# A change to a kernel

A Trainium2 kernel in raw Bass. Each change is traced through the code before it is run; then its result is given, and at the end why.

## The inputs

From the reference program:

~~~python
kernel_name = 'mk_sandwich_d1_jaxref_r8_4d51bd'
~~~

The reference program's inputs, by name, type and shape:

~~~text
L0_attn_x: float32 [4, 512, 128]
L0_attn_Wq: float32 [128, 128]
L0_attn_Wk: float32 [128, 128]
L0_attn_Wv: float32 [128, 128]
L0_attn_Wo: float32 [128, 128]
L0_ffn_w_ln1: float32 [128]
L0_ffn_Wq: float32 [128, 1024]
L0_ffn_Wkva: float32 [128, 48]
L0_ffn_Wkvb: float32 [16, 512]
L0_ffn_Wo: float32 [1024, 128]
L0_ffn_w_ln2: float32 [128]
L0_ffn_Wgate: float32 [128, 8]
L0_ffn_expert_bias: float32 [8]
L0_ffn_Wg: float32 [8, 128, 64]
L0_ffn_Wu: float32 [8, 128, 64]
L0_ffn_Wd: float32 [8, 64, 128]
L0_ffn_sWg: float32 [1, 128, 64]
L0_ffn_sWu: float32 [1, 128, 64]
L0_ffn_sWd: float32 [1, 64, 128]
~~~

## The kernel

This version passes the check below. Parts that the changes do not touch are left out, as marked.

~~~python
from contextlib import ExitStack
import concourse.bass as bass
from concourse import mybir
F32 = mybir.dt.float32
F32R = mybir.dt.float32r
BF16 = mybir.dt.bfloat16
ALU = mybir.AluOpType
ACT = mybir.ActivationFunctionType
AX = mybir.AxisListType
P = 128
B, T, C = 4, 512, 128
NT = T // P
H = 16
G, HG = 4, 4
D1 = C // H
# ... lines 16 to 18 left out
E, I = 8, 64
EPS = 1e-5
MROW = 96
TWO_ONES = 1.0 + 0x3F80 / 2.0 ** 23
# ... lines 23 to 33 left out
    hh, k = 2 * (c // 5) + (c % 5) // 2, (c % 5) % 2
# ... lines 35 to 37 left out
LAYER = [PHASES[n // G][0] for n in range(NG)]
# ... lines 39 to 42 left out
def beside():
    def prep1(b, at):
        names = ("ln1", "ln1n", "x1T", "q1", "k1", "parts1", "parts1b", "store1")
        return [(*slot, name, b, 0) for slot, name in zip((*at[:4], at[3], *at[5:], at[-1]), names)]
    def row(b, *stages):
        out = []
        for (n, h), name, part in stages:
            out.append((n, h, name, b, part))
            if name in ("o1y", "lnb", "route"):
                out.append((*divmod(HG * n + h + 1, HG), name + "2", b, part))
        return out
    def experts(b, n, tight):
        k = 4 * n
        order = [("o2T", 0), ("o2y", 0), ("rms2", 0), ("x3T", 0), ("logit", 0), ("route", 0), ("shared", 0), ("pairA", 0),
                 ("pairA", 1), ("combT", 0), ("pairB", 0), ("pairA", 2), ("pairB", 1), ("pairA", 3), ("pairB", 2),
                 ("pairB", 3), ("y3", 0), ("fin", 0)]
        slots = ((1, 2, 4, 5, 6, 7, 7, 8, 9, 10, 11, 11, 12, 12, 13, 14, 14, 15) if tight else
                 (1, 2, 4, 5, 6, 7, 7, 8, 9, 10, 11, 12, 12, 13, 14, 14, 15, 17))
# ... lines 61 to 70 stand in the diff
    plan += [(1 + g, 0, "load1", 1, g) for g in range(G)]
    plan += [(part // HG, part % HG, "clear2", 0, part) for part in range(G + 1)]
    plan += prep1(2, ((1, 1), (1, 2), (1, 3), (2, 1), (2, 2), (2, 3), (3, 1)))
    plan += row(2, ((4, 3), "v1", 0), ((8, 2), "v1c", 0))
    plan += [(5 + g, 0, "load1", 2, g) for g in range(G)]
    plan += row(0, ((5, 0), "o1T", 0), ((5, 1), "o1y", 0), ((6, 0), "lna", 0), ((6, 2), "lna2", 0), ((7, 0), "lnb", 0),
                ((7, 1), "x2T", 0), ((7, 2), "kst", 0), ((7, 2), "latv", 0), ((7, 3), "qabs", 0), ((7, 3), "kst2", 0),
                ((8, 0), "qabs", 1), ((8, 0), "ropeA", 0), ((8, 0), "ropeA", 1), ((8, 1), "ropeB", 0), ((8, 2), "ropeB", 1),
                ((8, 2), "ropeA", 2), ((8, 2), "ropeA", 3), ((8, 3), "ropeB", 2), ((9, 0), "ropeB", 3), ((9, 1), "load2", 0), ((9, 3), "load2", 1), ((10, 2), "load2", 2),
                ((11, 2), "load2", 3))
    plan += prep1(3, ((9, 1), (9, 2), (9, 3), (10, 0), (10, 1), (10, 3), (11, 0)))
    plan += row(3, ((10, 2), "v1", 0), ((12, 2), "v1c", 0))
    plan += [(12, g, "load1", 3, g) for g in range(G)]
    plan += row(1, ((9, 1), "o1T", 0), ((9, 3), "o1y", 0), ((10, 2), "lna", 0), ((11, 0), "lna2", 0), ((11, 2), "lnb", 0),
                ((12, 0), "x2T", 0), ((12, 1), "kst", 0), ((12, 1), "latv", 0), ((12, 2), "qabs", 0),
                ((12, 3), "qabs", 1), ((12, 3), "kst2", 0), ((13, 0), "ropeA", 0), ((13, 0), "ropeA", 1), ((13, 1), "ropeB", 0), ((13, 2), "ropeB", 1),
                ((13, 2), "ropeA", 2), ((13, 2), "ropeA", 3), ((13, 3), "ropeB", 2), ((14, 0), "ropeB", 3), ((16, 3), "load2", 0), ((17, 0), "load2", 1),
                ((17, 1), "load2", 2), ((17, 2), "load2", 3))
    plan += row(2, ((13, 0), "o1T", 0), ((13, 1), "o1y", 0), ((14, 0), "lna", 0), ((14, 2), "lna2", 0), ((15, 0), "lnb", 0),
                ((15, 2), "x2T", 0), ((15, 3), "qabs", 0), ((16, 0), "qabs", 1), ((16, 1), "kst", 0),
                ((16, 2), "latv", 0), ((16, 2), "kst2", 0), ((17, 0), "ropeA", 0), ((17, 0), "ropeA", 1), ((17, 1), "ropeB", 0), ((17, 2), "ropeB", 1),
                ((17, 2), "ropeA", 2), ((17, 2), "ropeA", 3), ((17, 3), "ropeB", 2), ((18, 0), "ropeB", 3), ((21, 0), "load2", 0), ((22, 0), "load2", 1),
                ((23, 0), "load2", 2), ((24, 0), "load2", 3))
    plan += row(0, ((20, 0), "experts_in", 0))
    plan += row(0, ((18, 1), "o2T", 0), ((18, 2), "o2y", 0), ((19, 0), "rms2", 0), ((20, 1), "x3T", 0), ((20, 2), "logit", 0),
# ... lines 96 to 98 left out
    plan += row(3, ((21, 0), "o1T", 0), ((21, 1), "o1y", 0), ((21, 3), "lna", 0), ((22, 1), "lna2", 0), ((22, 3), "lnb", 0),
                ((23, 0), "x2T", 0), ((23, 1), "qabs", 0), ((23, 2), "qabs", 1), ((23, 2), "ropeA", 0), ((23, 2), "ropeA", 1), ((23, 3), "ropeB", 0), ((24, 0), "ropeB", 1),
                ((24, 0), "ropeA", 2), ((24, 0), "ropeA", 3), ((24, 1), "ropeB", 2),
                ((24, 1), "kst", 0), ((24, 2), "latv", 0), ((24, 2), "kst2", 0), ((24, 3), "ropeB", 3), ((25, 0), "load2", 0), ((26, 0), "load2", 1),
                ((27, 0), "load2", 2), ((28, 0), "load2", 3))
    plan += experts(1, 25, False)
    two = experts(2, 29, True)
    plan += [e for e in two if e[2] not in ("y3", "fin")]
    plan += row(3, ((33, 1), "o2T", 0), ((33, 1), "o2y", 0)) + row(2, ((33, 1), "y3", 0))
    plan += row(3, ((33, 1), "rms2", 0), ((33, 1), "x3T", 0), ((33, 1), "logit", 0)) + row(2, ((33, 1), "fin", 0))
    plan += [(33, 2, name, 3, part) for name, part in (
# ... lines 110 to 112 left out
    return sorted(plan, key=lambda e: (e[0], e[1]))
BESIDE = beside()
LAST = max(e[0] for e in BESIDE)
TAKES = {"turnmax": (1, 0, 0, 0), "x1T": (1, 0, 0, 0), "q1": (2, 0, 1, 0), "k1": (0, 0, 1, 0), "v1": (1, 0, 0, 0), "wprod": (2, 0, 0, 0),
         "wturn": (1, 0, 0, 0), "ln1": (0, 1, 0, 0), "ln1n": (0, 0, 0, 1), "o1T": (1, 0, 0, 0), "o1y": (1, 0, 0, 0), "o1y2": (0, 1, 0, 0),
         "lna2": (0, 1, 0, 0), "lnb": (0, 0, 0, 1), "x2T": (1, 0, 0, 0), "kst": (2, 0, 1, 0),
         "latv": (1, 0, 0, 0), "qabs": (1, 0, 0, 0), "ropeA": (2, 0, 1, 0), "ropeA2": (0, 0, 1, 0), "o2T": (2, 0, 0, 0), "o2y": (1, 1, 0, 0),
# ... lines 120 to 123 left out
for _, _, _stage, _b, _part in BESIDE:
    BANK0[_stage, _b, _part], NORM0[_stage, _b], JOB0[_stage, _b, _part], TILE0[_stage, _b] = _n
    if _stage in ("x1T", "x2T", "x3T"):
# ... lines 127 to 130 left out
for _u in range(_n[0]):
    _k = _u - BANK0["o2T", B - 1, 0]
    BANK.append(4 if _u == BANK0["y3", B - 1, 0] else 6 + _u % 2 if _k < 0 else (6, 7, 0, 1, 2, 3)[_k % 6])
# ... lines 134 to 137 left out
for _, _, _stage, _b, _part in BESIDE:
# ... lines 139 to 142 left out
for _, _, _stage, _b, _part in BESIDE:
    if _stage in ("qabs", "ropeB"):
        QTILE[_stage, _b, _part] = len(QTILE)
SCALE_OF, TURN_ORDER, _k = {}, {}, 0
for _, _, _stage, _b, _ in BESIDE:
    if _stage in ("ln1", "o1y2", "lna2", "o2y", "y3"):
        _k += 1
        SCALE_OF[{"ln1": "ln1n", "o1y2": "lna", "lna2": "lnb", "o2y": "rms2", "y3": "fin"}[_stage], _b] = _k
        _k += _stage == "lna2"
    if _stage in ("ln1n", "lnb", "rms2"):
        TURN_ORDER[_stage, _b] = len(TURN_ORDER)
ONT_AFTER, _k = {}, 0
for _, _, _stage, _b, _ in BESIDE:
# ... lines 156 to 158 left out
def block_program(nc, x, wqkv, wo1, wkva, wq_nope, wq_rope, wkvb, wo2, ln1w, ln2w, wgate, gbias, wgu, wgu_s, wd,
                  wd_s, ident, masks, rope1, ropek, ropeq, rank, expert_rows, out):
    with ExitStack() as ctx:
        def sb(name, shape, dt=F32):
            return ctx.enter_context(nc.sbuf_tensor(name, shape, dt))
        def sem(name):
            return ctx.enter_context(nc.semaphore(name))
        wqkv_sb = sb("wqkv_sb", [P, 3, C])
# ... lines 167 to 178 left out
        maskb = sb("maskb", [P, 2, P], BF16)
        rope1_sb = sb("rope1_sb", [P, 2, T])
# ... lines 181 to 184 left out
        half = sb("half", [P, NT])
        xs = [sb(f"x{b}", [P, NT, C]) for b in range(B)]
# ... lines 187 to 189 left out
        mv = [sb(f"mv{k}", [P, NT, 2]) for k in range(4)]
        ve = [sb(f"ve{k}", [P, NT]) for k in range(4)]
        rstd = [sb(f"rstd{k}", [P, NT]) for k in range(4)]
        nmean = [sb(f"nmean{k}", [P, NT]) if k != 2 else None for k in range(4)]
# ... lines 194 to 200 left out
        QS1 = sb("QS1", [P, H, T], BF16)
        KS1 = sb("KS1", [P, H, T], BF16)
        V1 = sb("V1", [P, NT, H, 32])
        QC = sb("QC", [P, 2, 2, T], F32R)
        QS2 = sb("QS2", [P, H, T], F32R)
# ... lines 206 to 208 left out
        NM = sb("NM", [P, NT, H])
# ... lines 210 to 213 left out
        PG = sb("PG", [P, 2, UNITS, T])
        OT = sb("OT", [P, T])
        rec = sb("rec", [P, NT, HG])
        ON1 = sb("ON1", [P, NT, H * D1])
# ... lines 218 to 222 left out
        masks_sb = PG[:, 0, 8, 0:2 * P].rearrange("p (a b) -> p a b", a=2)
        erow_sb = pa_flat[:, 8 * T:9 * T].rearrange("p (a b) -> p a b", a=4)
        wkvb_sb = pa_flat[:, 9 * T:9 * T + H * LAT].rearrange("p (g h r) -> p g h r", g=G, h=HG)
        wco_t = pa_flat[:, 9 * T + H * LAT:9 * T + 2 * H * LAT].rearrange("p (a b) -> p a b", a=2)
# ... lines 227 to 230 left out
        k_flat = KS1[:].rearrange("p a t -> p (a t)").bitcast(F32)
# ... lines 232 to 244 left out
        hres = [sb("hres0", [P, NT, C])[:], room1[:, 3 * T:4 * T].rearrange("p (t c) -> p t c", t=NT),
                room1[:, 2 * T:3 * T].rearrange("p (t c) -> p t c", t=NT),
                k_flat[:, T:2 * T].rearrange("p (t c) -> p t c", t=NT)]
        scr_1 = nc.dram_tensor("scr_1", [B, 5, 2, P, T], BF16, kind="Internal")
        scr_2 = nc.dram_tensor("scr_2", [B, 6, 2, P, T], F32, kind="Internal")
        ps = ctx.enter_context(nc.psum_tensor("ps", [P, 8, T], F32))
# ... lines 251 to 256 stand in the diff
        score_fill, fill_read = sem("score_fill"), sem("fill_read")
        rec_ready = sem("rec_ready")
        m_step, m_copied = sem("m_step"), sem("m_copied")
        m_stacked = [sem(f"m_stacked{g}") for g in range(G)]
        st_ready, exp_done = sem("st_ready"), sem("exp_done")
        causal = sem("causal")
        pv, ot_ready, o_turned, on_ready = sem("pv"), sem("ot_ready"), sem("o_turned"), sem("on_ready")
        bank_full = sem("bank_full")
        bank_read = [sem(f"bank_read{k}") for k in range(8)]
        y_normed, yc_normed, hres_ready, scale_ready = sem("y_normed"), sem("yc_normed"), sem("hres_ready"), sem("scale_ready")
        var_ready, xn_ready, x1_ready = sem("var_ready"), sem("xn_ready"), sem("x1_ready")
        xT1_ready, xT2_ready, xT3_ready = sem("xT1_ready"), sem("xT2_ready"), sem("xT3_ready")
        terms_ready, whole_ready = sem("terms_ready"), [sem("whole_ready0"), sem("whole_ready1")]
        job_done = [sem("job_done0"), sem("job_done1")]
        high1, middle1, rest1, low1 = ([sem(f"{name}{k}") for k in range(2)] for name in ("high1", "middle1", "rest1", "low1"))
        blocks_zero = sem("blocks_zero")
        stored1 = sem("stored1")
        stack1_in = [sem(f"stack1_in{g}") for g in range(G)]
        vc_ready, v1_ready, v2_ready = sem("vc_ready"), sem("v1_ready"), sem("v2_ready")
        k_high, k_low = sem("k_high"), sem("k_low")
        ont_ready, y_ready = sem("ont_ready"), sem("y_ready")
        q_high, q_low = sem("q_high"), sem("q_low")
        q_stored = [sem("q_stored0"), sem("q_stored1")]
        stack2_in = [sem(f"stack2_in{g}") for g in range(G)]
        gate_in, gate_exp, comb_ready, ct_high, ct_low = (sem("gate_in"), sem("gate_exp"), sem("comb_ready"),
                                                          sem("ct_high"), sem("ct_low"))
        tanh_ready, gated, h_ready = sem("tanh_ready"), sem("gated"), sem("h_ready")
# ... lines 284 to 291 stand in the diff
                 (wgate_sb[:], wgate[:]), (gbias_sb[:], gbias[:]), (rank_sb[:], rank[:]))
        BLOCK_LOADS = []
        for h in range(HG):
            rows, heads = slice(NOPE * h, NOPE * h + NOPE), slice(G * h, G * h + G)
# ... lines 296 to 302 stand in the diff
            return bank_read[BANK[u]], USE[u] + 1
        def joined(j):
            return whole_ready[j % 2], j // 2 + 1
        def stream(engine_main, stages):
            for n in range(-3, LAST + 1):
                for hh in range(HG):
                    if n >= -2:
                        engine_main(n, hh)
                    for m, h, stage, b, part in BESIDE:
                        if (m, h) == (n, hh) and stage in stages:
                            stages[stage](b, part)
        block = ctx.enter_context(nc.Block())
        @block.sync
        def _(sp):
            x_seq = x.rearrange("(b n p) c -> b p n c", b=B, p=P)
            out_seq = out.rearrange("(b n p) c -> b p n c", b=B, p=P)
# ... lines 319 to 326 stand in the diff
                g = m % G
                sp.wait_ge(m_copied, m + 1)
                if LAYER[m] == 1:
                    sp.dma_start(QS1[MROW:MROW + 3, HG * g:HG * g + HG, :],
                                 MP[:, m % 2, 0:T // 2].bitcast(BF16)).then_inc(m_stacked[g], 16)
# ... lines 332 to 341 stand in the diff
                        sp.wait_ge(ready[k], b + 1)
                    for copy in ((a, 3 + a) if a < 2 else (a,)):
                        sp.dma_start(scr_1[b, copy].rearrange("k p t -> p k t"), halves[:, a]).then_inc(stored1, 16)
# ... lines 345 to 351 stand in the diff
                heads = slice(HG * g, HG * g + HG)
                first = 10 * b * P + HG * g
                rows = [[2 * H * T, 3 * D1], [0, 3], [1, HG * T]]
                sp.dma_start(QS1[0:72, heads, :], bass.AP(scr_1, first * T, rows)).then_inc(stack1_in[g], 16)
                rows = [[2 * H * T, 3 * D1], [2 * P * T, 3], [1, HG * T]]
                sp.dma_start(KS1[0:72, heads, :], bass.AP(scr_1, (first + H) * T, rows)).then_inc(stack1_in[g], 16)
            def store2(stage):
                def _(b, part):
                    c = QTILE[stage, b, part]
                    sp.wait_ge(q_low, c + 1)
                    tile = part if stage == "qabs" else 2 + part
                    sp.dma_start(scr_2[b, tile].rearrange("a p t -> p a t"), QC[:, c % 2, :, :].bitcast(F32))\
                      .then_inc(q_stored[c % 2], 16)
                return _
            def load2(b, g):
                pair = 2 * (g // 2)
                tiles = [QTILE["qabs", b, 0], QTILE["qabs", b, 1], QTILE["ropeB", b, pair], QTILE["ropeB", b, pair + 1]]
                for k in range(2):
                    sp.wait_ge(q_stored[k], 16 * max([c // 2 + 1 for c in tiles if c % 2 == k] + [1]))
                if b == 0:
                    sp.wait_ge(cleared, LAYER2)
                else:
                    sp.wait_ge(st_ready, UNITS * (first_group(2, b - 1) + g + 1))
                heads = slice(HG * g, HG * g + HG)
                for a in range(2):
                    for t in range(2):
                        sp.dma_start(QS2[DK2 * a + 8 * t:DK2 * a + 8 * t + 8, heads, :].bitcast(F32),
                                     scr_2[b, t, a].rearrange("(r h) t -> r h t", h=H)[:, heads, :])\
                          .then_inc(stack2_in[g], 16)
                    for odd in range(2):
                        rows = scr_2[b, 2 + pair + odd, a, 64 * (g % 2):64 * (g % 2) + 64]
                        sp.dma_start(QS2[DK2 * a + LAT + odd:DK2 * a + DK2:2, heads, :].bitcast(F32),
                                     rows.rearrange("(h i) t -> i h t", h=HG)).then_inc(stack2_in[g], 16)
            def experts_in(b, _):
                sp.wait_ge(st_ready, UNITS * (first_group(1, B - 1) + G))
                for dst, src in LATE_LOADS:
                    sp.dma_start(dst, src).then_inc(loaded_late, 16)
# ... lines 389 to 395 stand in the diff
        def _(pe):
            def products(dst, n, h, i, k):
                if LAYER[n] == 1:
                    pe.matmul(dst, QS1[0:MROW, h, P * i:P * i + P], KS1[0:MROW, h, 0:P * k], start=True, stop=False)
                else:
                    pe.matmul(dst, QS2[0:MROW, h, P * i:P * i + P], K1[0:MROW, SEQ[n] % 2, 0:P * k], start=True,
                              stop=False)
                return pe.matmul(dst[:, P * (k - 1):P * k], identb[:], maskb[:, 0, :], start=False, stop=True)
# ... lines 404 to 416 left out
            def scores_t1(dst, h, j):
                q0 = P * j
                return pe.matmul(dst, KS1[:, h, q0:q0 + P], QS1[:, h, q0:T], start=True, stop=True)
# ... lines 420 to 469 left out
            def main(n, hh):
                if hh == 0 and n + 2 < NG:
                    m = n + 2
                    if m == 0:
                        pe.wait_ge(consts_ready, CONSTS)
# ... lines 475 to 492 left out
            def turnmax(n, _):
                pe.wait_ge(m_step, MSTEPS[n + 1])
                dst = bank(BANK0["turnmax", n, 0])
# ... lines 496 to 503 left out
            def turn_tile(stage):
                def _(b, part):
                    u = BANK0[stage, b, part]
                    if u == 0:
                        pe.wait_ge(loaded_first, ALL_FIRST)
                    pe.wait_ge(xn_ready, TURN_OF.index(u) + 1)
                    dst = bank(u)
                    for t in range(NT):
                        mm = pe.transpose(dst[:, P * t:P * t + P], xn[:, t, :], ident_sb[:])
                    mm.then_inc(bank_full, 1)
                return _
            def project(u, w, xT, rows=P):
# ... lines 516 to 522 stand in the diff
                    project(BANK0["q1", b, 0] + k, wuv_sb[:, k, :], xT1)
            def v1(b, _):
                dst = bank(BANK0["v1", b, 0])
                for t in range(NT):
                    mm = pe.matmul(dst[:, P * t:P * t + P], xT1[:, P * t:P * t + P], wqkv_sb[:, 2, :], start=True, stop=True)
                mm.then_inc(bank_full, 1)
            def wprod(b, _):
                u = BANK0["wprod", 0, 0]
                pe.wait_ge(loaded, ALL_LOADED)
                for k, w in enumerate((wqn_sb, wo2_sb)):
                    dst = bank(u + k)
                    for g in range(G):
                        mm = pe.matmul(dst[:, 0:H * LAT].rearrange("c (h g r) -> c g h r", h=HG, g=G)[:, g], w[:, g, :],
                                       wkvb_sb[:, g], start=True, stop=True)
                    mm.then_inc(bank_full, 1)
            def wturn(b, _):
                u = BANK0["wturn", 0, 0]
# ... lines 540 to 571 left out
            def qabs(b, part):
                pe.wait_ge(xT2_ready, b + 1)
                project(BANK0["qabs", b, part], wabs_sb[:, part, :], xT2[:])
# ... lines 575 to 631 left out
            stream(main, dict(
                y3part=y3part, turnmax=turnmax, x1T=turn_tile("x1T"), q1=q1, v1=v1, wprod=wprod, wturn=wturn, o1T=o1T,
                o1y=outputs("o1y", lambda b: ONT_AFTER["o1T", b], [wo1_sb[:]]), x2T=turn_tile("x2T"), kst=kst, latv=latv,
                qabs=qabs, ropeA=ropeA, o2T=o2T,
# ... lines 636 to 638 left out
        def _(act):
            act.wait_ge(blocks_zero, 1)
            for dst, src in BLOCK_LOADS:
                act.dma_start(dst, src).then_inc(loaded, 16)
            def main(n, hh):
                if 0 <= n < NG:
                    u = n * UNITS + 5 * (hh // 2) + 2 * (hh % 2)
                    scale = (D1 if LAYER[n] == 1 else D2) ** -0.5
                    if hh == 0 and n >= 2:
                        act.wait_ge(pv, n - 1)
                    if n <= 1 and hh == 0:
                        act.wait_ge(consts_ready, WCO if n else CONSTS)
                    for k in range(2 + hh % 2):
                        act.wait_ge(st_ready, u + k + 1)
                        act.activation(PG[:, n % 2, unit_place(LAYER[n], (u + k) % UNITS), :], ps[:, ST0 + (u + k) % 3, :],
                                       ACT.Exp, scale=scale).then_inc(exp_done, 1)
# ... lines 655 to 662 left out
            def turnmax(m, _):
                if m >= 2:
                    act.wait_ge(m_stacked[(m - 2) % G], 16 * ((m - 2) // G + 1))
                src = full(BANK0["turnmax", m, 0])
# ... lines 667 to 669 left out
                else:
                    act.activation(MP[0:2 * HG, m % 2, :], src[0:2 * HG, :], ACT.Copy).then_inc(m_copied, 1)
                act.wait_ge(m_copied, m + 1)
                act.sem_inc(bank_read[bank_of(BANK0["turnmax", m, 0])], 1)
            def take(stage, dst, ready, scale=1.0):
                def _(b, part):
                    src = full(BANK0[stage, b, part])
                    act.activation(dst, src, ACT.Copy, scale=scale).then_inc(ready, 1)
                    act.wait_ge(ready, b + 1)
                    act.sem_inc(bank_read[bank_of(BANK0[stage, b, part])], 1)
                return _
            def parts1(b, _):
# ... lines 682 to 687 left out
            def parts1b(b, _):
# ... lines 689 to 692 left out
            def v1(b, _):
                src = full(BANK0["v1", b, 0])
                if b:
                    act.wait_ge(v1_ready, b)
                act.activation(vc[:].rearrange("p t c -> p (t c)"), src, ACT.Copy).then_inc(vc_ready, 1)
                act.wait_ge(vc_ready, b + 1)
                act.sem_inc(bank_read[bank_of(BANK0["v1", b, 0])], 1)
            def turned(stage):
                def _(b, part):
                    for a in range(TAKES[stage][0]):
                        u = BANK0[stage, b, 0] + a
                        src = full(u)
                        act.activation(ONT[:, a, :], src, ACT.Copy).then_inc(ont_ready, 1)
                        act.wait_ge(ont_ready, ONT_AFTER[stage, b] - TAKES[stage][0] + a + 1)
                        act.sem_inc(bank_read[bank_of(u)], 1)
# ... lines 708 to 716 left out
            def latv(b, _):
                src = full(BANK0["latv", b, 0])
# ... lines 719 to 722 left out
                act.activation(V2[:, b % 2, :, 0:LAT], src[:, 0:NT * LAT].rearrange("p (t r) -> p t r", t=NT), ACT.Copy)\
                   .then_inc(v2_ready, 1)
                act.wait_ge(v2_ready, b + 1)
                act.sem_inc(bank_read[bank_of(BANK0["latv", b, 0])], 1)
# ... lines 727 to 729 left out
            def qabs(b, part):
                c = QTILE["qabs", b, part]
                src = full(BANK0["qabs", b, part])
                slot_sent(c)
                act.activation(QC[:, c % 2, 0, :], src, ACT.Copy).then_inc(q_high, 1)
            def ropeB(b, part):
                c, j = QTILE["ropeB", b, part], JOB0["ropeA", b, part]
# ... lines 737 to 742 left out
            def o1y(b, _):
                u = BANK0["o1y", b, 0]
                src = full(u)
                if b:
                    act.wait_ge(x1_ready, b)
                act.activation(y_b[:].rearrange("p t c -> p (t c)"), src, ACT.Copy).then_inc(y_ready, 1)
                act.wait_ge(y_ready, b + 1)
                act.sem_inc(bank_read[bank_of(u)], 1)
            def affine(dst, src, scales, adds):
                for t in range(NT):
                    last = act.activation(dst[:, t, :], src[:, t, :], ACT.Identity, scale=scales[:, t:t + 1],
# ... lines 754 to 759 left out
            def ln1n(b, _):
                if b == 0:
                    return
                act.wait_ge(scale_ready, SCALE_OF["ln1n", b])
                tile_free("ln1n", b)
                affine(xn, xs[b], rstd[0], nmean[0]).then_inc(xn_ready, 1)
            def lna(b, _):
                act.wait_ge(scale_ready, SCALE_OF["lna", b])
                affine(y_b, y_b, rstd[1], nmean[1]).then_inc(y_normed, 1)
            def lnb(b, _):
                act.wait_ge(scale_ready, SCALE_OF["lnb", b] + 1)
                tile_free("lnb", b)
                affine(xn, xs[b], rstd_xn, nmean_xn).then_inc(xn_ready, 1)
            def lnb2(b, _):
                if b == 2:
                    act.wait_ge(stored1, STORED1 * B)
                affine(hres[b], xs[b], rstd[1], nmean[1]).then_inc(hres_ready, 1)
            def rms2(b, _):
                act.wait_ge(scale_ready, SCALE_OF["rms2", b])
                tile_free("rms2", b)
                affine(xn, hres[b], rstd[2], None).then_inc(xn_ready, 1)
            def fin(b, _):
                act.wait_ge(scale_ready, SCALE_OF["fin", b])
                affine(y_c, y_c, rstd[3], nmean[3]).then_inc(yc_normed, 1)
            def combT(b, _):
                src = full(BANK0["combT", b, 0])
                act.activation(CT[0:E, :], src[0:E, :], ACT.Copy).then_inc(ct_high, 1)
            def tanh(stage):
                def _(b, part):
                    k = 5 * b + (0 if stage == "shared" else part + 1)
                    rows = I if stage == "shared" else P
                    src = full(BANK0[stage, b, part])
                    if k >= 2:
                        act.wait_ge(gated, k - 1)
                    act.activation(sg[0:rows, k % 2, :], src[0:rows, :], ACT.Tanh, scale=0.5).then_inc(tanh_ready, 1)
                return _
            stream(main, dict(
                turnmax=turnmax, x1T=take("x1T", xT1, xT1_ready), v1=v1, parts1=parts1, parts1b=parts1b,
                o1T=turned("o1T"), o1y=o1y, ln1n=ln1n, lna=lna, lnb=lnb, lnb2=lnb2, rms2=rms2, fin=fin,
                x2T=take("x2T", xT2[:], xT2_ready, ln1w_sb[:]), kst2=kst2, latv=latv, qabs=qabs, ropeB=ropeB,
                o2T=turned("o2T"), x3T=take("x3T", xT3, xT3_ready, ln2w_sb[:]), logit=logit, combT=combT,
                shared=tanh("shared"), pairA=tanh("pairA")))
        @block.gpsimd
        def _(pool):
            steps = [0]
            def step(ins):
                steps[0] += 1
# ... lines 807 to 813 stand in the diff
                    power(chain)
# ... lines 815 to 823 stand in the diff
            def lna2(b, _):
                scale("lna2", 1)(b, 0)
                k = SCALE_OF["lnb", b]
                pool.wait_ge(scale_ready, k)
                step(pool.tensor_tensor(sq[:], mv[1][:, :, 1], rstd[1][:], ALU.mult))
                step(pool.tensor_tensor(sq[:], sq[:], rstd[1][:], ALU.mult))
                step(pool.tensor_scalar(sq[:], sq[:], EPS, None, ALU.add))
                step(pool.tensor_tensor(sq[:], sq[:], half[:], ALU.pow))
                if b:
                    pool.wait_ge(xn_ready, TURN_ORDER["lnb", b - 1] + 1)
                pool.tensor_tensor(rstd_xn[:], rstd[1][:], sq[:], ALU.mult)
                pool.tensor_tensor(nmean_xn[:], nmean[1][:], sq[:], ALU.mult).then_inc(scale_ready, 1)
            def fin(b, _):
                pool.wait_ge(yc_normed, b + 1)
                pool.tensor_tensor(xs[b][:], xs[b][:], y_c, ALU.add).then_inc(out_ready, 1)
# ... lines 839 to 841 left out
            def clear2(_, part):
                if part < G:
                    clear(pool.memset(QS2[64:P, HG * part:HG * part + HG].bitcast(F32), 0.0), V1_ONES + 1 + part)
                else:
# ... lines 846 to 850 left out
                    clear(pool.memset(K1[MROW:P].bitcast(F32), 1.0), n + 5)
            def join_terms(stage, ops):
                def _(b, part):
                    j = JOB0[stage, b, part]
                    if stage == "k1" and b == 0:
                        return
                    pool.wait_ge(terms_ready, j + 1)
                    pool.tensor_tensor(whole[:, j % 2, :], terms[:, j % 2, 0, :], terms[:, j % 2, 1, :], ops[part % 2])\
                        .then_inc(whole_ready[j % 2], 1)
                return _
            def parts1(b, _):
                for k, stage in enumerate(("q1", "k1")):
# ... lines 863 to 866 left out
                    pool.tensor_tensor(terms[:, j, 0, :], whole[:, j, :], halves[:, 0, k, :], ALU.subtract).then_inc(rest1[k], 1)
            def parts1b(b, _):
                for k, stage in enumerate(("q1", "k1")):
# ... lines 870 to 873 left out
                    pool.tensor_tensor(halves[:, 2, k, :], terms[:, j, 0, :], halves[:, 1, k, :], ALU.subtract).then_inc(low1[k], 1)
                    pool.wait_ge(low1[k], b + 1)
                    pool.sem_inc(job_done[j], 1)
            def v1c(b, _):
# ... lines 878 to 880 left out
                pool.tensor_copy(V1[:, :, :, 0:D1], vc[:].rearrange("p t (h d) -> p t h d", h=H)).then_inc(v1_ready, 1)
            def ropeB(b, part):
                c, j = QTILE["ropeB", b, part], JOB0["ropeA", b, part] % 2
# ... lines 884 to 886 left out
                pool.tensor_tensor(QC[:, c % 2, 1, :], whole[:, j, :], QC[:, c % 2, 0, :].bitcast(F32), ALU.subtract)\
                    .then_inc(q_low, 1)
                pool.wait_ge(q_low, c + 1)
                pool.sem_inc(job_done[j], 1)
# ... lines 891 to 905 left out
            def main(n, hh):
                if hh == 0 and 1 <= n <= NG and LAYER[n - 1] == 1:
                    causal_blocks1(n - 1)
                if hh == 2 and 0 <= n < NG and LAYER[n] == 2:
                    causal_blocks2(n)
            clear(pool.memset(half[:], -0.5), HALF)
# ... lines 912 to 918 stand in the diff
        @block.vector
        def _(dve):
            steps = [0]
            def step(ins):
                steps[0] += 1
                ins.then_inc(dve_step, 1)
                dve.wait_ge(dve_step, steps[0])
            def moments(src, chain):
                for t in range(NT):
                    last = dve.bn_stats(stats[:, t, :], src[:, t, :])
                step(last)
                for t in range(NT):
# ... lines 931 to 938 stand in the diff
            def reduce_fill(n, k, src, dst):
                dve.wait_ge(score_fill, n * FILLS + k + 1)
                dve.tensor_reduce(dst, src, AX.X, ALU.max, negate=True).then_inc(fill_read, 1)
            def maximum(n, hh, i):
                h = HG * (n % G) + hh
                k = 2 * hh + hh // 2 + i
                bank = ps[:, (n * FILLS + k) % 2, :]
                src, dst = ((bank, NM[:, 3, h:h + 1]), (bank[:, 0:3 * P], NM[:, 2, h:h + 1]),
                            (bank.rearrange("p (a k) -> p a k", a=2), NM[:, 1, h - 1:h + 1]),
                            (bank.rearrange("p (a k) -> p a k", a=4), NM[:, 0, h - hh:h + 1]))[i]
                reduce_fill(n, k, src, dst)
            def split_max(n, i):
                m = NM[:, :, HG * (n % G):HG * (n % G) + HG]
                if i == 0:
                    dve.wait_ge(fill_read, (n + 1) * FILLS)
                    if n:
                        dve.wait_ge(bank_full, BANK0["turnmax", n - 1, 0] + 1)
                elif MSTEPS[n] + i < MSTEPS[n + 1]:
                    dve.wait_ge(m_step, MSTEPS[n] + i)
                if LAYER[n] == 1:
                    if i == 0:
                        dve.tensor_copy(MB[:, :, 0, :], m).then_inc(m_step, 1)
                    elif i == 1:
                        dve.tensor_tensor(MRest[:], m, MB[:, :, 0, :], ALU.subtract).then_inc(m_step, 1)
                    elif i == 2:
                        dve.tensor_copy(MB[:, :, 1, :], MRest[:]).then_inc(m_step, 1)
                    else:
                        dve.tensor_tensor(MB[:, :, 2, :], MRest[:], MB[:, :, 1, :], ALU.subtract).then_inc(m_step, 1)
                elif i == 0:
                    dve.tensor_copy(MF[:, :, 0, :], m).then_inc(m_step, 1)
                elif i == 1:
                    dve.tensor_tensor(MF[:, :, 1, :], m, MF[:, :, 0, :].bitcast(F32), ALU.subtract).then_inc(m_step, 1)
            def divide(n, i):
                w, on = (D1, ON1) if LAYER[n] == 1 else (LAT, ON2)
# ... lines 973 to 981 left out
                if n == first_group(2, 0):
                    dve.wait_ge(stored1, STORED1 * B)
                dve.tensor_tensor(on[:].rearrange("p t (h d) -> p t h d", h=H)[:, :, HG * (n % G):HG * (n % G) + HG, :],
                                  bank[:, :, :, 0:w], rec[:].unsqueeze(3).to_broadcast([P, NT, HG, w]), ALU.mult)\
# ... lines 986 to 995 left out
            def ln1(b, _):
                if b == 0:
                    dve.wait_ge(x0_loaded, 16)
                else:
                    dve.wait_ge(x_loaded, 16 * (B - 1))
                moments(xs[b], 0)
                layer_var(0)
            def consts(b, _):
# ... lines 1004 to 1015 stand in the diff
                    if j >= 2:
                        dve.wait_ge(job_done[j % 2], j // 2)
                    for k in range(2):
                        src = full(u + k)
                        last = dve.tensor_tensor(terms[:, j % 2, k, :], src, table[:, k, :], ALU.mult)
                        last.then_inc(bank_read[bank_of(u + k)], 1)
                    dve.wait_ge(*was_read(u + 1))
                    dve.sem_inc(terms_ready, 1)
                return _
            def rotation_of_pair(u, j, second, table):
                if j >= 2:
                    dve.wait_ge(job_done[j % 2], j // 2)
                for k in range(2):
                    bank = u + (1 - k if second else k)
                    last = dve.tensor_tensor(terms[:, j % 2, k, :], full(bank), table[:, k, :], ALU.mult)
                    if second:
                        last.then_inc(bank_read[bank_of(bank)], 1)
                if second:
                    dve.wait_ge(*was_read(u))
                    dve.sem_inc(terms_ready, 1)
                else:
# ... lines 1037 to 1043 stand in the diff
                rotation_of_pair(BANK0["q1", b, 0], j, True, rope1_sb)
                if b == 0:
                    dve.tensor_tensor(whole[:, j % 2, :], terms[:, j % 2, 0, :], terms[:, j % 2, 1, :], ALU.subtract)\
                       .then_inc(whole_ready[j % 2], 1)
            def parts1(b, _):
                if b == 0:
                    j = JOB0["k1", 0, 0] % 2
                    dve.wait_ge(high1[1], 1)
                    dve.tensor_tensor(terms[:, j, 0, :], whole[:, j, :], halves[:, 0, 1, :], ALU.subtract).then_inc(rest1[1], 1)
            def parts1b(b, _):
                if b == 0:
                    j = JOB0["k1", 0, 0] % 2
                    dve.wait_ge(middle1[1], 1)
                    dve.tensor_tensor(halves[:, 2, 1, :], terms[:, j, 0, :], halves[:, 1, 1, :], ALU.subtract).then_inc(low1[1], 1)
                    dve.wait_ge(low1[1], 1)
                    dve.sem_inc(job_done[j], 1)
            def ln1n(b, _):
                if b == 0:
                    dve.wait_ge(scale_ready, SCALE_OF["ln1n", 0])
                    for t in range(NT):
                        last = dve.tensor_scalar(xn[:, t, :], xs[0][:, t, :], rstd[0][:, t:t + 1], nmean[0][:, t:t + 1],
                                                 ALU.mult, ALU.add)
# ... lines 1066 to 1068 left out
            def wprod(b, _):
                dve.wait_ge(loaded, ALL_LOADED)
                dve.tensor_copy(erow[:], erow_sb).then_inc(consts_ready, 1)
                u = BANK0["wprod", 0, 0]
                dve.tensor_copy(wabs_sb[:].rearrange("p a b -> p (a b)").rearrange("p (r h) -> p r h", h=H),
                                full(u)[:, 0:H * LAT].rearrange("p (h r) -> p r h", h=H)).then_inc(bank_read[bank_of(u)], 1)
                dve.tensor_copy(wco_t.rearrange("p a b -> p (a b)"), full(u + 1)[:, 0:H * LAT])\
                   .then_inc(bank_read[bank_of(u + 1)], 1)
            def wturn(b, _):
                u = BANK0["wturn", 0, 0]
                dve.tensor_copy(wco_sb[:].rearrange("p a b -> p (a b)"), full(u)[:, 0:2 * P]).then_inc(bank_read[bank_of(u)], 1)
                dve.wait_ge(*was_read(u))
                dve.sem_inc(consts_ready, 1)
# ... lines 1082 to 1087 left out
            def lna2(b, _):
                dve.wait_ge(x1_ready, b + 1)
                moments(xs[b], 1)
                layer_var(1)
            def kst2(b, _):
                j = JOB0["kst", b, 0]
                dve.wait_ge(k_high, b + 1)
                dve.tensor_tensor(K2[0:2 * DK2, b % 2, :], whole[0:2 * DK2, j % 2, :],
                                  K1[0:2 * DK2, b % 2, :].bitcast(F32), ALU.subtract).then_inc(k_low, 1)
                dve.wait_ge(k_low, b + 1)
                dve.sem_inc(job_done[j % 2], 1)
            def qabs(b, part):
                u, c = BANK0["qabs", b, part], QTILE["qabs", b, part]
# ... lines 1101 to 1103 left out
                dve.tensor_tensor(QC[:, c % 2, 1, :], full(u), QC[:, c % 2, 0, :].bitcast(F32), ALU.subtract)\
                   .then_inc(q_low, 1)
                dve.wait_ge(q_low, c + 1)
                dve.sem_inc(bank_read[bank_of(u)], 1)
            def o2y(b, _):
                u = BANK0["o2y", b, 0]
                dve.wait_ge(hres_ready, b + 1)
                dve.tensor_tensor(hres[b], hres[b], full(u).rearrange("p (t c) -> p t c", t=NT), ALU.add)\
# ... lines 1112 to 1114 left out
                step(dve.tensor_tensor(sums[:], mv[2][:, :, 0], mv[2][:, :, 0], ALU.mult))
                dve.scalar_tensor_tensor(out=ve[2][:], in0=sums[:], scalar=EPS, in1=mv[2][:, :, 1], op0=ALU.add,
                                         op1=ALU.add).then_inc(var_ready, 1)
            def wide(v):
                return v.unsqueeze(2).to_broadcast([P, NT, E])
            def logit(b, _):
                u = BANK0["logit", b, 0]
                dve.tensor_tensor(lg, full(u)[:, 0:NT * E].rearrange("p (t e) -> p t e", t=NT),
                                  gbias_sb[:].unsqueeze(1).to_broadcast([P, NT, E]), ALU.add).then_inc(bank_read[bank_of(u)], 1)
                dve.wait_ge(*was_read(u))
                step(dve.tensor_reduce(mx, lg, AX.X, ALU.max))
                dve.tensor_tensor(key, lg, wide(mx), ALU.subtract).then_inc(gate_in, 1)
# ... lines 1127 to 1136 left out
            def route2(b, _):
# ... lines 1138 to 1142 left out
                dve.tensor_tensor(comb, s2, wide(sums[:]), ALU.mult).then_inc(comb_ready, 1)
            def combT(b, _):
# ... lines 1145 to 1149 left out
                dve.sem_inc(bank_read[bank_of(u)], 1)
            def gate(stage):
                def _(b, part):
                    u = BANK0[stage, b, part]
                    k = 5 * b + (0 if stage == "shared" else part + 1)
                    rows, row = (I, 4) if stage == "shared" else (P, part)
# ... lines 1156 to 1158 left out
                    dve.scalar_tensor_tensor(out=gs[0:rows, :], in0=sg[0:rows, k % 2, :], scalar=1.0,
                                             in1=full(u)[0:rows, :], op0=ALU.add, op1=ALU.mult).then_inc(gated, 1)
                    dve.wait_ge(gated, k + 1)
                    dve.sem_inc(bank_read[bank_of(u)], 1)
# ... lines 1163 to 1165 left out
                    if stage == "shared":
                        dve.wait_ge(*was_read(u + 1))
                        dve.sem_inc(h_ready, 1)
                return _
            def pairB(b, part):
# ... lines 1171 to 1173 left out
                dve.tensor_tensor(HH[:, part, :], HH[:, part, :], full(u), ALU.mult).then_inc(h_ready, 1)
                dve.wait_ge(h_ready, 5 * b + part + 2)
                dve.sem_inc(bank_read[bank_of(u)], 1)
# ... lines 1177 to 1186 left out
            dve.memset(KS1[64:P].bitcast(F32), 0.0).then_inc(consts_ready, 1)
            stream(main, dict(
                ln1=ln1, ln1n=ln1n, parts1=parts1, parts1b=parts1b, consts=consts, q1=q1, k1=k1, wprod=wprod, wturn=wturn,
# ... lines 1190 to 1192 left out
def _constants(np):
# ... lines 1194 to 1203 left out
    rope1 = np.stack([cos1[d % half1], np.where(d < half1, -1, 1)[:, None].astype(np.float32) * sin1[d % half1]], axis=1)
    rope1 = np.repeat(rope1, H, axis=0)
# ... lines 1206 to 1217 left out
    return dict(ident=ident, masks=masks, rope1=rope1, ropek=ropek, ropeq=ropeq, rank=rank, expert_rows=rows)
def _layouts(np, w):
# ... lines 1220 to 1223 left out
    wqkv = np.stack([wq[plain1].T, wq[turned1].T, wk[plain1].T, wk[turned1].T, a["L0_attn_Wv"].T], axis=1)
# ... lines 1225 to 1253 left out
~~~

## The check

Each version is built for the chip and then run in the instruction-level simulator with its race detector on. The run must end, and the outputs must be finite and agree with the reference within bounds. A version can fail by a data race, a semaphore race, a deadlock, NaN or inf, wrong values, a read of memory that it has not written, or a refusal by the build. The simulator fills memory that was never written with NaN and refuses most reads of bytes that still belong to an earlier tile.

## Change 1, to the kernel above

~~~diff
--- before.py
+++ after.py
@@ -61,10 +61,11 @@
         return row(b, *((divmod(k + s, HG), name, part) for s, (name, part) in zip(slots, order)))
     plan = [(n - 1, 1, "turnmax", n, 0) for n in range(NG)]
     pre = -3
-    plan += [(pre, 0, name, 0, 0) for name in ("ln1", "ln1n", "consts", "x1T", "q1", "k1", "parts1", "parts1b", "v1",
-                                                 "v1c", "store1")]
+    plan += [(pre, 0, name, b, 0) for name, b in (
+        ("ln1", 0), ("ln1n", 0), ("consts", 0), ("x1T", 0), ("q1", 0), ("k1", 0), ("ln1", 1), ("parts1", 0), ("ln1s", 1),
+        ("parts1b", 0), ("v1", 0), ("v1c", 0), ("store1", 0))]
     plan += [(pre, 0, "load1", 0, g) for g in range(G)]
-    plan += row(1, ((pre, 0), "ln1", 0), ((pre, 0), "ln1n", 0)) + row(0, ((pre, 0), "wprod", 0), ((pre, 0), "wturn", 0))
+    plan += row(1, ((pre, 0), "ln1n", 0)) + row(0, ((pre, 0), "wprod", 0), ((pre, 0), "wturn", 0))
     plan += [(pre, 0, name, 1, 0) for name in ("x1T", "q1", "k1")]
     plan += row(1, ((-2, 0), "v1", 0), ((-2, 0), "parts1", 0), ((-2, 2), "parts1b", 0), ((-2, 3), "store1", 0),
                 ((4, 2), "v1c", 0))
@@ -251,6 +252,7 @@
         ST0, BK_O = 2, 5
         loaded_first, loaded_qkv, loaded, x_loaded = sem("loaded_first"), sem("loaded_qkv"), sem("loaded"), sem("x_loaded")
         x0_loaded, wuv_ready = sem("x0_loaded"), sem("wuv_ready")
+        loaded_rope, ones_ready = sem("loaded_rope"), sem("ones_ready")
         loaded_late = sem("loaded_late")
         consts_ready, cleared = sem("consts_ready"), sem("cleared")
         dve_step, pool_step = sem("dve_step"), sem("pool_step")
@@ -284,8 +286,7 @@
         out_ready, out_sent = sem("out_ready"), sem("out_sent")
         odd_rows = ropeq.rearrange("(r two) k t -> r two k t", two=2)[:, 1]
         FIRST_LOADS = ((ident_sb[:], ident[:]), (masks_sb, masks[:]))
-        QKV_LOADS = [(wqkv_sb[:], wqkv[:, 0:5:2])]
-        QKV_LOADS += [(rope1_sb[2 * H * d + H * s:2 * H * d + H * s + H], rope1[H * d:H * d + H]) for d in range(D1 // 2) for s in range(2)]
+        ROPE_LOADS = [(rope1_sb[2 * H * d + H * s:2 * H * d + H * s + H], rope1[H * d:H * d + H]) for d in range(D1 // 2) for s in range(2)]
         LOADS = ((erow_sb, expert_rows[:]),
                  (wo1_sb[:], wo1[:]), (ln1w_sb[:], ln1w[:]), (wkva_sb[:], wkva[:]), (wqr_sb[:], wq_rope[:, 0]),
                  (ropek_sb[:], ropek[:]), (ropeq_sb[0:P // 2], odd_rows), (ropeq_sb[P // 2:P], odd_rows), (ln2w_sb[:], ln2w[:]),
@@ -296,7 +297,7 @@
             BLOCK_LOADS += [(wqn_sb[rows], wq_nope[:, heads]), (wo2_sb[rows], wo2[:, heads]), (wkvb_sb[rows, :, h, :], wkvb[:, heads])]
         LATE_LOADS = ((wgu_sb, wgu[:]), (wgus_sb, wgu_s[:]), (wd_sb, wd[:]), (wds_sb, wd_s[:]))
         STORED1 = 16 * 5
-        ALL_FIRST, ALL_QKV, ALL_LOADED = 16 * len(FIRST_LOADS), 16 * len(QKV_LOADS), 16 * (len(LOADS) + len(BLOCK_LOADS))
+        ALL_FIRST, ALL_LOADED = 16 * len(FIRST_LOADS), 16 * (len(LOADS) + len(BLOCK_LOADS))
         STACK_ZEROS, CONSTS, EROW, WCO = 1, 2, 3, 4
         HALF, QUERY_ZEROS, V1_ONES, LAYER2 = 1, 2, 3, 3 + G + 5
         def was_read(u):
@@ -319,8 +320,11 @@
             sp.dma_start(xs[0][:], x_seq[0]).then_inc(x0_loaded, 16)
             for dst, src in FIRST_LOADS:
                 sp.dma_start(dst, src).then_inc(loaded_first, 16)
-            for dst, src in QKV_LOADS:
-                sp.dma_start(dst, src).then_inc(loaded_qkv, 16)
+            sp.dma_start(wqkv_sb[:], wqkv[:, 0:5:2]).then_inc(loaded_qkv, 16)
+            for dst, src in ROPE_LOADS:
+                sp.dma_start(dst, src).then_inc(loaded_rope, 16)
+            for k in range(1, B):
+                sp.dma_start(xs[k][:], x_seq[k]).then_inc(x_loaded, 16)
             for dst, src in LOADS:
                 sp.dma_start(dst, src).then_inc(loaded, 16)
             def turnmax(m, _):
@@ -332,10 +336,6 @@
                 else:
                     sp.dma_start(QS2[MROW:MROW + 2, HG * g:HG * g + HG, :].bitcast(F32),
                                  MP[0:2 * HG, m % 2, :]).then_inc(m_stacked[g], 16)
-            def ln1(b, _):
-                if b == 0:
-                    for k in range(1, B):
-                        sp.dma_start(xs[k][:], x_seq[k]).then_inc(x_loaded, 16)
             def store1(b, _):
                 for a, ready in enumerate((high1, middle1, low1)):
                     for k in range(2):
@@ -345,7 +345,7 @@
             def load1(b, g):
                 sp.wait_ge(stored1, STORED1 * (b + 1))
                 if b == 0:
-                    sp.wait_ge(consts_ready, CONSTS)
+                    sp.wait_ge(ones_ready, 1)
                     sp.wait_ge(cleared, QUERY_ZEROS)
                 else:
                     sp.wait_ge(st_ready, UNITS * (first_group(1, b - 1) + g + 1))
@@ -389,7 +389,7 @@
             def fin(b, _):
                 sp.wait_ge(out_ready, b + 1)
                 sp.dma_start(out_seq[b], xs[b][:]).then_inc(out_sent, 16)
-            stream(lambda n, hh: None, dict(turnmax=turnmax, ln1=ln1, store1=store1, load1=load1, qabs=store2("qabs"), ropeB=store2("ropeB"),
+            stream(lambda n, hh: None, dict(turnmax=turnmax, store1=store1, load1=load1, qabs=store2("qabs"), ropeB=store2("ropeB"),
                               load2=load2, experts_in=experts_in, fin=fin))
             sp.wait_ge(out_sent, 16 * B)
         @block.tensor
@@ -516,7 +516,7 @@
                 pe.matmul(bank(u)[0:rows, :], w, xT, start=True, stop=True).then_inc(bank_full, 1)
             def q1(b, _):
                 if b == 0:
-                    pe.wait_ge(loaded_qkv, ALL_QKV)
+                    pe.wait_ge(loaded_qkv, 16)
                     pe.wait_ge(wuv_ready, 2)
                 pe.wait_ge(xT1_ready, b + 1)
                 for k in range(2):
@@ -807,7 +807,11 @@
                 ins.then_inc(pool_step, 1)
                 pool.wait_ge(pool_step, steps[0])
             def power(chain):
-                step(pool.tensor_tensor(rstd[chain][:], ve[chain][:], half[:], ALU.pow))
+                if chain == 2:
+                    step(pool.tensor_tensor(rstd[chain][:], ve[chain][:], half[:], ALU.pow))
+                else:
+                    step(pool.scalar_tensor_tensor(out=rstd[chain][:], in0=mv[chain][:, :, 1], scalar=EPS, in1=half[:], op0=ALU.add,
+                                                   op1=ALU.pow))
             def scale(stage, chain):
                 def _(b, part):
                     pool.wait_ge(var_ready, NORM0[stage, b] + 1)
@@ -815,9 +819,18 @@
                     if stage == "o2y":
                         pool.sem_inc(scale_ready, 1)
                     else:
-                        pool.tensor_tensor(nmean[chain][:], nmean[chain][:], rstd[chain][:], ALU.mult)\
-                            .then_inc(scale_ready, 1)
+                        pool.scalar_tensor_tensor(out=nmean[chain][:], in0=mv[chain][:, :, 0], scalar=-1.0, in1=rstd[chain][:],
+                                                  op0=ALU.mult, op1=ALU.mult).then_inc(scale_ready, 1)
                 return _
+            def consts(b, _):
+                pool.wait_ge(consts_ready, STACK_ZEROS)
+                pool.memset(KS1[MROW:P].bitcast(F32), TWO_ONES).then_inc(ones_ready, 1)
+                pool.wait_ge(ones_ready, 1)
+            def ln1(b, _):
+                if b != 1:
+                    scale("ln1", 0)(b, 0)
+            def ln1s(b, _):
+                scale("ln1", 0)(b, 0)
             def lna(b, _):
                 pool.wait_ge(y_normed, b + 1)
                 pool.tensor_tensor(xs[b][:], xs[b][:], y_b[:], ALU.add).then_inc(x1_ready, 1)
@@ -912,7 +925,7 @@
             clear(pool.memset(QS1[64:P].bitcast(F32), 0.0), QUERY_ZEROS)
             clear(pool.memset(V1[:], 1.0), V1_ONES)
             stream(main, dict(
-                clear2=clear2, ln1=scale("ln1", 0), q1=join_terms("q1", [ALU.add]), k1=join_terms("k1", [ALU.subtract]), parts1=parts1, parts1b=parts1b, v1c=v1c,
+                clear2=clear2, consts=consts, ln1=ln1, ln1s=ln1s, q1=join_terms("q1", [ALU.add]), k1=join_terms("k1", [ALU.subtract]), parts1=parts1, parts1b=parts1b, v1c=v1c,
                 o1y2=scale("o1y2", 1), lna=lna, lna2=lna2, kst=join_terms("kst", [ALU.add]),
                 ropeA=join_terms("ropeA", [ALU.subtract, ALU.add]), ropeB=ropeB,
                 o2y=scale("o2y", 2), y3=scale("y3", 3), fin=fin))
@@ -931,8 +944,7 @@
                     last = dve.bn_aggr(mv[chain][:, t, :], stats[:, t, :])
                 step(last)
             def layer_var(chain):
-                dve.tensor_scalar(nmean[chain][:], mv[chain][:, :, 0], -1.0, None, ALU.mult)
-                dve.tensor_scalar(ve[chain][:], mv[chain][:, :, 1], EPS, None, ALU.add).then_inc(var_ready, 1)
+                dve.sem_inc(var_ready, 1)
             def full(u):
                 dve.wait_ge(bank_full, u + 1)
                 return ps[:, bank_of(u), :]
@@ -1004,12 +1016,10 @@
                 dve.wait_ge(loaded_first, ALL_FIRST)
                 dve.tensor_copy(identb[:], ident_sb[:])
                 dve.tensor_copy(maskb[:], masks_sb)
-                dve.wait_ge(loaded_qkv, ALL_QKV)
+                dve.wait_ge(loaded_qkv, 16)
                 for k in range(2):
                     dve.tensor_copy(wuv_sb[:, k, :].rearrange("c (d s h) -> c d s h", d=D1 // 2, s=2),
                                     wqkv_sb[:, 0:2, P // 2 * k:P // 2 * k + P // 2].rearrange("c s (d h) -> c d s h", h=H))                       .then_inc(wuv_ready, 1)
-                dve.wait_ge(consts_ready, STACK_ZEROS)
-                dve.memset(KS1[MROW:P].bitcast(F32), TWO_ONES).then_inc(consts_ready, 1)
             def rotation(stage, table):
                 def _(b, part):
                     u, j = BANK0[stage, b, part], JOB0[stage, b, part]
@@ -1037,7 +1047,7 @@
                     last.then_inc(terms_ready, 1)
             def q1(b, _):
                 if b == 0:
-                    dve.wait_ge(loaded_qkv, ALL_QKV)
+                    dve.wait_ge(loaded_rope, 16 * len(ROPE_LOADS))
                 rotation_of_pair(BANK0["q1", b, 0], JOB0["q1", b, 0], False, rope1_sb)
             def k1(b, _):
                 j = JOB0["k1", b, 0]
~~~

### Trace

1. The hunks in order.
 - Plan: `ln1` of sequence 1 moves ahead of `parts1` of sequence 0, and a stage `ln1s` is added.
 - New semaphores `loaded_rope` and `ones_ready`.
 - `QKV_LOADS` is split into a `wqkv` load and `ROPE_LOADS`; `ALL_QKV` goes.
 - SP: the loads of `xs[1..3]` move to the start, and its `ln1` stage goes.
 - SP `load1(0)`: waits on `ones_ready` 1 in place of `consts_ready` `CONSTS`.
 - PE `q1`: waits `loaded_qkv` 16.
 - Pool: fused `power` and `nmean` read `mv`; new stages `consts` and `ln1s`; `ln1` now skips sequence 1.
 - DVE `layer_var`: only an increment of `var_ready`.
 - DVE `consts`: loses the wait for `STACK_ZEROS` and the memset of `KS1[MROW:P]` with its increment.
 - DVE `q1`: waits on `loaded_rope`.

2. Plan. All moved entries have key (-3, 0), and the sort is stable, so the written order holds. Does `ln1s` wait for a wrong norm index? Pool `ln1s` calls `scale("ln1", 0)(1, 0)`, so the closure reads `NORM0["ln1", 1]`. The `ln1` stages of sequences 0 and 1 come first among the norms, giving 0 and 1, so the wait is `var_ready` 2. DVE raises it to 2 after the moments of sequence 1. `SCALE_OF` still gives 1 and 2 for the two `ln1n` stages. How `TAKES` treats the name `ln1s` is in lines left out; nothing printed contradicts it.

3. Loads. `loaded_qkv` now has one DMA, so 16 means it has landed in full. `loaded_rope` is awaited at `16 * len(ROPE_LOADS)`, the whole count for all its DMAs. `x_loaded` receives 3 * 16 = 48, and DVE `ln1(1)` waits `16 * (B - 1)` = 48. The Trainium skill's DMA page says that only the full count proves landing, and these waits all take the full count. No wait precedes the moved SP loads, so DVE cannot be stuck on them.

4. Fused norms. With `scalar=EPS`, `op0=ALU.add`, `op1=ALU.pow`, the result is (var + EPS)^-0.5. Then mean * -1 * rstd gives `nmean`. Every operand is an SBUF tile of shape [P, NT]. Chain 2 still uses `ve[2]`, which its own DVE code writes. Can DVE overwrite `mv[0]` for sequence 1 while Pool reads it for sequence 0? DVE `ln1n(0)` waits `scale_ready` 1, which the last Pool read of `mv[0]` increments, and it comes before DVE `ln1(1)`. For chain 1, `lna2` on DVE waits `x1_ready`, which follows ACT's `lna`, which waits for the scale. These reads close.

5. Is `var_ready` raised early? `moments` ends with `step(last)`, which waits `dve_step` after the final `bn_aggr`. The separate `dve.sem_inc(var_ready, 1)` therefore comes after completion. The earlier `bn_aggr` instructions are on the same in-order engine.

6. The ones in `KS1`. Pool waits `consts_ready` 1, met by the DVE memset of `KS1[64:P]`, and then writes rows 96 to 127. Can a score matmul read them too early? SP `load1(0)` waits `ones_ready` 1 before it sends the stack DMAs that increment `stack1_in`. PE's wait on that semaphore is in lines left out; if it is there, the ones are ordered transitively. The DMA rows 0:72 do not meet rows 96:128.

7. Now the counter that lost its producer. The constants stay `STACK_ZEROS, CONSTS, EROW, WCO = 1, 2, 3, 4`. The producers before the change are:
 - `dve.memset(KS1[64:P].bitcast(F32), 0.0).then_inc(consts_ready, 1)`: 1.
 - `dve.memset(KS1[MROW:P].bitcast(F32), TWO_ONES).then_inc(consts_ready, 1)`: 2.
 - `dve.tensor_copy(erow[:], erow_sb).then_inc(consts_ready, 1)` in `wprod`: 3.
 - `dve.sem_inc(consts_ready, 1)` in `wturn`: 4.
 The four match the four names exactly.

8. After the change the second producer is gone. Its replacement on Pool is `.then_inc(ones_ready, 1)`, followed only by `pool.wait_ge(ones_ready, 1)`. Does any added line raise `consts_ready`? No `+` line does. The run is zeros 1, `erow` 2, `wturn` 3. `wprod` and `wturn` are planned once each, for sequence 0 at slot (-3, 0), so no repeat adds a fourth.

9. Consumers. PE at `m == 0` waits `CONSTS` = 2, now met by `erow`. That proves `identb` and `maskb` were issued earlier on DVE, and it does not block. ACT `main`, in its first trip n = 0, hh = 0, also waits 2 and passes. In the next trip n = 1, hh = 0, the line `act.wait_ge(consts_ready, WCO if n else CONSTS)` asks for 4. The semaphore stays at 3. Could an unprinted producer fill the gap? The passing code's names label each of the four printed increments, and a fifth ahead of `wturn` would make `WCO` pass before `wturn`; the printed lines leave none.

10. Consequence. ACT never issues the exponentials of group 1, so `exp_done` stops. Every later bank copy, norm and turn on ACT stops with it. PE, SP and DVE then run out of satisfied waits, and SP never reaches `out_sent` 64. No schedule avoids this, since the total number of increments is fixed.

11. Weighing. The norm rewrite, the load split and the moved memset close on printed waits, apart from PE's `stack1_in` wait noted above. The missing fourth increment of `consts_ready` is certain and is met at group 1. No race is seen before it. The forecast is a hang.

Verdict before the run: it deadlocks (chance of passing: 4 in 100).

### Result

The version was refused by the build.

~~~text
ValueError: I-5956: Engine Pool is invalid for TensorScalarPtr instruction. Must be DVE. A scalar_tensor_tensor runs only on the Vector engine (DVE), and the compiler refuses the program. Use nc.vector.scalar_tensor_tensor
  line 314, in stream: stages[stage](b, part)
  line 831, in ln1: scale("ln1", 0)(b, 0)
  line 818, in _: power(chain)
  line 813, in power: step(pool.scalar_tensor_tensor(out=rstd[chain][:], in0=mv[chain][:, :, 1], scalar=EPS, in1=half[:], op0=ALU.add,
~~~

## Trying a fix

The message refuses `scalar_tensor_tensor` on engine Pool; only DVE may run it. Its path, `ln1` to `scale` to `power(chain)`, ends at the fused `rstd` line the change added. Step 4 checked the arithmetic but not the engine. The fused `nmean` line is the same slip. The repair must keep the norms on Pool, reading `mv`, so each is split into `tensor_scalar` and `tensor_tensor`, forms Pool already runs in `lna2`, with `step` between dependent ones. Moving them to DVE would undo the change's aim. Steps 7 to 9 found a second fault behind the refusal: `consts_ready` keeps three printed increments while ACT waits for `WCO` = 4. Its missing second one goes on the DVE copy into `maskb`, whose readers `CONSTS` guards.

~~~diff
--- before.py
+++ after.py
@@ -808,9 +808,7 @@
                 pool.wait_ge(pool_step, steps[0])
             def power(chain):
-                if chain == 2:
-                    step(pool.tensor_tensor(rstd[chain][:], ve[chain][:], half[:], ALU.pow))
-                else:
-                    step(pool.scalar_tensor_tensor(out=rstd[chain][:], in0=mv[chain][:, :, 1], scalar=EPS, in1=half[:], op0=ALU.add,
-                                                   op1=ALU.pow))
+                if chain != 2:
+                    step(pool.tensor_scalar(ve[chain][:], mv[chain][:, :, 1], EPS, None, ALU.add))
+                step(pool.tensor_tensor(rstd[chain][:], ve[chain][:], half[:], ALU.pow))
             def scale(stage, chain):
                 def _(b, part):
@@ -820,6 +818,7 @@
                         pool.sem_inc(scale_ready, 1)
                     else:
-                        pool.scalar_tensor_tensor(out=nmean[chain][:], in0=mv[chain][:, :, 0], scalar=-1.0, in1=rstd[chain][:],
-                                                  op0=ALU.mult, op1=ALU.mult).then_inc(scale_ready, 1)
+                        step(pool.tensor_scalar(nmean[chain][:], mv[chain][:, :, 0], -1.0, None, ALU.mult))
+                        pool.tensor_tensor(nmean[chain][:], nmean[chain][:], rstd[chain][:], ALU.mult)\
+                            .then_inc(scale_ready, 1)
                 return _
             def consts(b, _):
@@ -1016,5 +1015,5 @@
                 dve.wait_ge(loaded_first, ALL_FIRST)
                 dve.tensor_copy(identb[:], ident_sb[:])
-                dve.tensor_copy(maskb[:], masks_sb)
+                dve.tensor_copy(maskb[:], masks_sb).then_inc(consts_ready, 1)
                 dve.wait_ge(loaded_qkv, 16)
                 for k in range(2):
~~~

No `scalar_tensor_tensor` is left in the printed Pool code, and every dependent pair of the split norms has a `step` wait between. `scale_ready` keeps one increment per norm. `consts_ready` runs 1, 2, 3, 4 again, all from DVE in order, so `WCO` is met. The risk lies in left-out lines: another reader that relied on the old `CONSTS` for the ones in `KS1`, or a reader of `nmean` or `mv` whose ordering changed. A pass is likely. Chance of passing: 77 in 100.

The patched version failed with a data race.

~~~text
RaceCondition: Serialization hazard (Pool instruction with Q7 core 6 writing SBUF partitions 96-111 then Pool instruction with Q7 core 0 writing SBUF partitions 96-111): the earlier instruction is Pool instruction #12 and engine Pool is only synchronized with Pool instructions through #11 when the current instruction issues; two Q7 cores both reading, or both writing, the same 16 SBUF partitions at the same time can corrupt data and hang the Pool engine (seen on trn2 hardware). Make the Pool engine wait for the earlier instruction's completion before it issues the current one.
Earlier instruction:
I-5962 :  PL TensorTensor wait:S[pool_step]>=3 out=[dt.float32@nmean0_set:[[4, 128], [1, 4]]] in=[dt.float32@nmean0_set:[[4, 128], [1, 4]], dt.float32@rstd0_set:[[4, 128], [1, 4]]] op=AluOpType.mult  update:S[scale_ready]++1
Current instruction:
[cut]
~~~

### A second try, on top of the first

The Pool refusal is gone; another fault that it hid shows now. The earlier instruction, Pool #12, is the last `nmean` product of `ln1` for sequence 0: it waits `pool_step` 3 and raises `scale_ready`. Pool is synchronized only through #11. The current instruction is cut, but the planned next Pool stage is the change's `consts`, whose memset covers `KS1[MROW:P]`, partitions 96 to 127. Cores are counted from the operand's start, so core 0 writes 96-111 there while core 6 writes them in the full-height product. Its only wait, `consts_ready` 1, concerns DVE. Pool must see `scale_ready` 1 before the memset; a wait in `consts` orders exactly this pair. The stage's closing `ones_ready` wait already guards what follows. The later `clear2` memsets into `QS2` follow `parts1b`, which waits on `low1`.

~~~diff
--- before.py
+++ after.py
@@ -824,4 +824,5 @@
             def consts(b, _):
                 pool.wait_ge(consts_ready, STACK_ZEROS)
+                pool.wait_ge(scale_ready, SCALE_OF["ln1n", 0])
                 pool.memset(KS1[MROW:P].bitcast(F32), TWO_ONES).then_inc(ones_ready, 1)
                 pool.wait_ge(ones_ready, 1)
~~~

`SCALE_OF["ln1n", 0]` is 1, raised by the product just before, so the wait must end and cannot deadlock. Later increments come from Pool itself after this wait, so the count is not ambiguous. The memset then starts with every earlier Pool instruction finished. What remains uncertain is the rest of the run, which this early stop hid: the moved ones and the early `CONSTS` count have readers in left-out lines. Chance of passing: 83 in 100.

The patched version passed the check.

The run confirms that the version with the split norms, the restored `consts_ready` increment and the `scale_ready` wait is clean; it was not run on a chip. No run tested the increment alone. The race message is cut before its second instruction. Core 0 on partitions 96-111 needs an operand that starts at 96, as the memset of `KS1[MROW:P]` does, and the wait added before that memset ended the report. The patch cures the fault and gives up the fusion. The extra `step` on the `nmean` scaling could probably go, if that scaling stood before the `ve` step.

## Why change 1 failed

The rule that a `scalar_tensor_tensor` runs only on the Vector engine comes from the message of the build. Before the change Pool computed these norms with `tensor_tensor`, and DVE prepared `nmean` and `ve` in `layer_var`.

Before the change the memset of `KS1[MROW:P]` ran on DVE, so Pool met no such pair there. An increment of `scale_ready` alone did not order them, since Pool itself did not wait on it.

The increment on the `maskb` copy mends a further fault that the trace had counted. What that shortage would do is not run here.

On a chip. The build refuses this version, so no program exists and nothing reaches a chip.

The trace in hindsight. Step 4 went wrong. It checked the arithmetic of the fused norms and the space of their operands ("Every operand is an SBUF tile of shape [P, NT]") and never asked whether `pool.scalar_tensor_tensor` is legal. The printed code gave a hint: the uses of `scalar_tensor_tensor` in the passing kernel's printed lines are `dve.` calls, while the printed Pool arithmetic uses `tensor_tensor` and `tensor_scalar`. The rule itself is in the message.

Step 6 followed the ones in `KS1` to their readers, but did not compare the moved memset, which starts at partition 96, with the Pool instruction before it, which starts at partition 0. Step 11 therefore counted both the norm rewrite and "the moved memset" among the parts that close, and both failed. It also wrote "No race is seen before it", while the race came in the first stages of the stream.

Step 11 ranked a hang first, although a refusal by the build comes before any run. Steps 7 and 8 count correctly, and the patched version restores the fourth increment; the hang itself was not reached in any run. Step 9's remark on PE's wait for 2 holds as written: it claims only that the `identb` and `maskb` copies were issued earlier on DVE. The kernel before the change, which passed, also gave those copies no increment of their own and relied on a later DVE increment.

To carry over. When a change moves or fuses work onto Pool, check first that the engine accepts the instruction kind: `scalar_tensor_tensor` is refused there. Do the first check before counting semaphores, since a build refusal precedes any hang.
